# A change to a kernel

A Trainium2 kernel in raw Bass. Each change is traced through the code before it is run; then its result is given, and at the end why.

## The inputs

The reference program's inputs, by name, type and shape:

~~~text
L0_attn_x: float32 [4, 512, 512]
L0_attn_Wq: float32 [512, 512]
L0_attn_Wk: float32 [128, 512]
L0_attn_Wv: float32 [128, 512]
L0_attn_Wo: float32 [512, 512]
L0_ffn_w_fc: float32 [2048, 512]
L0_ffn_w_proj: float32 [512, 2048]
L1_attn_Wq_a: float32 [512, 384]
L1_attn_q_norm_w: float32 [384]
L1_attn_Wq_b: float32 [384, 3072]
L1_attn_Wk_rope: float32 [512, 64]
L1_attn_Wkv_a: float32 [512, 128]
L1_attn_kv_norm_w: float32 [128]
L1_attn_Wkv_b: float32 [128, 4096]
L1_attn_Wo: float32 [2048, 512]
L1_ffn_W1: float32 [7, 512, 512]
L1_ffn_Wg: float32 [7, 512, 512]
L1_ffn_W2: float32 [7, 512, 512]
L1_ffn_Ws1: float32 [512, 512]
L1_ffn_Wsg: float32 [512, 512]
L1_ffn_Ws2: float32 [512, 512]
L1_ffn_gate_w: float32 [512, 7]
L1_ffn_gate_b: float32 [7]
L1_ffn_biases: float32 [7]
~~~

## The kernel

This version passes the check below. Parts that the changes do not touch are left out, as marked.

~~~python
from contextlib import ExitStack, contextmanager
import concourse.bass as bass
import numpy as np
from concourse import mybir
F32 = mybir.dt.float32
F32R = mybir.dt.float32r
ALU = mybir.AluOpType
ACT = mybir.ActivationFunctionType
AX = mybir.AxisListType
P = 128
D = 512
KD = D // P
BATCH, SEQ = 4, 512
TILES = BATCH * SEQ // P
TPB = SEQ // P
# ... lines 16 to 18 left out
    def __init__(self, sem, base=0):
        self.sem, self.base, self.n = sem, base, 0
    def inc(self, instruction, by=1):
        instruction.then_inc(self.sem, by)
        self.n += by
    def wait(self, engine, n=None):
# ... lines 25 to 29 left out
    engine.nop(nofuse=True)
# ... lines 31 to 44 left out
HEADS, GROUPS, HS = 16, 4, 32
PER_GROUP = HEADS // GROUPS
SCORE_OFFSET = [0, 128, 384, 768]
SCORE_COLS = 1280
# ... lines 49 to 55 stand in the diff
        sem = ctx.enter_context(semaphores(nc))
        psum = ctx.enter_context(nc.psum_tensor("a_psum", [P, 8, 512], F32))
        w_hi = sb("a_w_hi", [P, KD, 1280], F32R)
        w_lo = sb("a_w_lo", [P, KD, 1280], F32R)
        WQ, WK, WV, WO = 0, 512, 640, 768
        mask = sb("a_mask", [P, SCORE_COLS])
# ... lines 62 to 73 left out
        masked = sb("a_masked", [P, 2, SCORE_COLS])
        probs = sb("a_probs", [P, 2, SCORE_COLS])
# ... lines 76 to 85 stand in the diff
        weights_lo = sem("a_weights_lo")
# ... lines 87 to 118 left out
        def batches(engine, batch):
            with engine.Fori(0, BATCH - 1) as b:
                batch(b, True)
            batch(BATCH - 1, False)
# ... lines 123 to 128 stand in the diff
                rows = slice(P * k, P * k + P)
# ... lines 130 to 135 stand in the diff
                for g in range(GROUPS):
# ... lines 137 to 142 left out
                for g in range(GROUPS):
                    rows = slice(HS * g, HS * g + HS)
# ... lines 145 to 154 stand in the diff
            pool.memset(v_pad[:], 0.0).then_inc(v_zeroed, 1)
            pool.wait_ge(const_ready, 1)
            with pool.Fori(0, BATCH) as b:
                wait_apart(pool, var_ready, b * TPB + TPB)
                pool.tensor_scalar(ve[:], meanvar[:, :, 1], LN_EPS, None, ALU.add).then_inc(ve_ready, 1)
# ... lines 160 to 162 left out
        def _(act):
            for k in range(KD):
                act.wait_ge(loaded[k], 16 * 4)
                act.activation(w_hi[:, k, :], w_raw[:, k % 2, :], ACT.Copy).then_inc(weights_hi, 1)
# ... lines 167 to 174 left out
            def batch(b, more):
# ... lines 176 to 194 left out
                for s in range(HEADS + 4):
                    if 0 <= s - 2 < HEADS:
                        keep_pt(s - 2)
                    if s < HEADS:
                        if s >= 2:
                            act.wait_ge(turned, b * HEADS + s - 1)
                        for i in range(TPB):
                            act.wait_ge(masked_ready, (b * HEADS + s) * TPB + i + 1)
                            o, n = SCORE_OFFSET[i], P * (i + 1)
                            act.activation(probs[:, s % 2, o:o + n], masked[:, s % 2, o:o + n], ACT.Exp,
                                           bias=low[:, s % 2, i:i + 1], scale=-1.0,
# ... lines 206 to 211 stand in the diff
                    keep_x(b + 1)
            keep_x(0, True)
# ... lines 214 to 224 stand in the diff
                wait_apart(dve, stat_ready, b * TPB + TPB)
                for t in range(TPB):
# ... lines 227 to 232 stand in the diff
            def keep_x_low(b, t):
                dve.wait_ge(xt_hi_ready, b * TPB + (t + 1))
                cols = slice(P * t, P * t + P)
                dve.tensor_tensor(xt_lo[:, :, cols], psum[:, t, :].rearrange("p (k n) -> p k n", k=KD),
                                  xt_hi[:, :, cols].bitcast(F32), ALU.subtract).then_inc(xt_lo_ready, 1)
            def batch(b, more):
                for n, (slot, bank) in enumerate(zip((4, 0, 1, 2, 3), QK_BANKS)):
                    dve.wait_ge(qk_hi_ready, b * 5 + (n + 1))
                    dve.tensor_tensor(qk_lo[:, slot, :], psum[:, bank, :], qk_hi[:, slot, :].bitcast(F32),
                                      ALU.subtract).then_inc(qk_lo_ready, 1)
# ... lines 243 to 265 left out
                def keep_y(g):
                    dve.wait_ge(y_hi_ready, b * GROUPS + g + 1)
                    dve.tensor_tensor(y_lo[:, g, :], psum[:, 6 + g % 2, :], y_hi[:, g, :].bitcast(F32),
                                      ALU.subtract).then_inc(y_lo_ready, 1)
# ... lines 270 to 282 left out
                for t in range(TPB):
                    dve.wait_ge(out_ready, b * TPB + (t + 1))
                    tile = row(x_res, b * TPB + t)
# ... lines 286 to 300 stand in the diff
                    k, (a, c) = chunks[j // 3], ((lhs_hi, rhs_hi), (lhs_hi, rhs_lo), (lhs_lo, rhs_hi))[j % 3]
# ... lines 302 to 307 left out
            def turn_x(b):
                for t in range(TPB):
                    pe.wait_ge(xn_ready, b * TPB + (t + 1))
                    for k in range(KD):
                        ins = pe.transpose(psum[:, t, P * k:P * k + P], xn[:, t, P * k:P * k + P], ident[:])
                    ins.then_inc(xn_turned, 1)
            def batch(b, more):
# ... lines 315 to 320 left out
                def values(t):
                    product(psum[:, V_BANKS[t], P * t:P * t + P], xt(xt_hi, P * t, P), xt(xt_lo, P * t, P),
                            w(w_hi, WV, P), w(w_lo, WV, P), range(KD)).then_inc(projected, 1)
# ... lines 324 to 349 left out
                def mix(h):
# ... lines 351 to 357 left out
                    first = 3 * HS - HS * j
# ... lines 359 to 373 left out
                if more:
                    turn_x(b + 1)
                pe.wait_ge(y_lo_ready, b * GROUPS + GROUPS)
                for t in range(TPB):
# ... lines 378 to 384 stand in the diff
PIECES = 4
Q_MAX = 128.0
BIT_EPS = 1e-6
def tiles_in_steps(engine, step):
# ... lines 389 to 392 left out
            step(j * 2 + (2 + u), u, False, False)
# ... lines 394 to 400 stand in the diff
        sem = ctx.enter_context(semaphores(nc))
        psum = ctx.enter_context(nc.psum_tensor("b_psum", [P, 8, 512], F32))
        FC, PROJ = 0, 1
        TURN_X_BANK, OUT_BANK = 6, 7
# ... lines 405 to 411 stand in the diff
        above = sb("b_above", [P, 2])
# ... lines 413 to 422 left out
        xn = sb("b_xn", [P, 2, D])
# ... lines 424 to 433 left out
        h_scale = sb("b_h_scale", [P, 2, 2])
# ... lines 435 to 441 stand in the diff
        gamma_ready = sem("b_gamma_ready")
        neg_ready = sem("b_neg_ready")
        tern_ready = [sem("b_tern_fc_ready"), sem("b_tern_proj_ready")]
# ... lines 445 to 457 left out
        xq_lo_ready = sem("b_xq_lo_ready")
# ... lines 459 to 475 left out
        added = sem("b_added")
# ... lines 477 to 490 stand in the diff
            pool.memset(minus_half[:], -0.5).then_inc(const_ready, 1)
            pool.wait_ge(const_ready, 2)
            def x_deviation(t, par):
                wait_apart(pool, x_var, t + 1)
                pool.tensor_scalar(x_ve[:, par:par + 1], x_mv[:, par, 1:2], 1.0 + BIT_EPS, BIT_EPS * LN_EPS,
                                   ALU.mult, ALU.add).then_inc(x_ve_ready, 1)
# ... lines 497 to 526 left out
            def step(t, par, first, last):
                nxt = None if last or (isinstance(t, int) and t == TILES - 1) else t + 1
# ... lines 529 to 531 left out
                if not last:
                    h_deviation(t, par)
# ... lines 534 to 546 stand in the diff
                               scale=x_rstd[:, par:par + 1]).then_inc(x_norm, 1)
            def keep_x(t, par):
# ... lines 549 to 551 left out
            def gelu(t, par):
                for s in range(4):
                    act.wait_ge(fc_ready, 4 * t + s + 1)
                    act.activation(h[:, par, 512 * s:512 * s + 512], psum[:, s, :], ACT.Gelu,
                                   scale=gamma[:, FC:FC + 1]).then_inc(gelu_ready, 1)
# ... lines 557 to 560 left out
            def keep_h(t):
                for s in range(4):
                    act.wait_ge(h_turned, 4 * t + s + 1)
                    act.activation(ht_hi[:, 4 * s:4 * s + 4, :],
# ... lines 565 to 573 stand in the diff
                if nxt is not None:
                    normalise_x(nxt, 1 - par)
                if not last:
                    gelu(t, par)
                if not first:
# ... lines 579 to 583 left out
            act.wait_ge(gamma_ready, 3)
            tiles_in_steps(act, step)
# ... lines 586 to 593 stand in the diff
                dve.tensor_scalar(gamma[:, w:w + 1], total, mean, None, ALU.mult).then_inc(gamma_ready, 1)
                dve.tensor_scalar(above[:, w:w + 1], total, 0.5 * mean, 0.5 * BIT_EPS, ALU.mult, ALU.add)\
                   .then_inc(gamma_ready, 1)
# ... lines 597 to 604 stand in the diff
                        dve.wait_ge(tern_ready[1], k)
                    dve.tensor_scalar(negative[:], raw[:, k, :], below[:, w:w + 1], None, ALU.is_lt)\
                       .then_inc(neg_ready, 1)
                    dve.wait_ge(neg_ready, PIECES * w + k + 1)
                    dve.scalar_tensor_tensor(out=tern[w][:, k, :], in0=raw[:, k, :], scalar=above[:, w:w + 1],
                                             in1=negative[:], op0=ALU.is_gt, op1=ALU.subtract)\
                       .then_inc(tern_ready[w], 1)
            def x_variance(t, par):
                dve.bn_stats(x_stats[:, par, :], row(x_res, t)).then_inc(x_stat, 1)
# ... lines 614 to 621 left out
            def keep_x_low(t, par):
                dve.wait_ge(xq_hi_ready, t + 1)
                dve.tensor_tensor(xq_lo[:, par, :, :], psum[:, TURN_X_BANK, :].rearrange("p (k n) -> p k n", k=KD),
                                  xq_hi[:, par, :, :].bitcast(F32), ALU.subtract).then_inc(xq_lo_ready, 1)
# ... lines 626 to 656 left out
            def add(t):
                dve.wait_ge(proj_ready, t + 1)
                dve.scalar_tensor_tensor(out=row(x_res, t), in0=psum[:, OUT_BANK, :], scalar=gamma[:, PROJ:PROJ + 1],
                                         in1=row(x_res, t), op0=ALU.mult, op1=ALU.add).then_inc(added, 1)
# ... lines 661 to 670 stand in the diff
                if nxt is not None:
                    x_variance(nxt, other)
                if not first:
# ... lines 674 to 680 stand in the diff
                if not last:
                    h_variance(t, par)
                if not first:
# ... lines 684 to 689 stand in the diff
        @block.tensor
        def _(pe):
            def total(w):
                pe.wait_ge(const_ready, 2)
                pe.wait_ge(row_summed, w + 1)
                pe.matmul(psum[:, TURN_X_BANK, 0:1], ones[:], row_sum[:, w:w + 1], start=True, stop=True)\
                  .then_inc(total_ready, 1)
            def turn_x(t, par):
                pe.wait_ge(xq_ready, t + 1)
                for k in range(KD):
                    ins = pe.transpose(psum[:, TURN_X_BANK, P * k:P * k + P], xn[:, par, P * k:P * k + P], ident[:])
                ins.then_inc(x_turned, 1)
            def fc(t, par, first):
                pe.wait_ge(xq_lo_ready, t + 1)
# ... lines 704 to 720 left out
            def proj(t, chunks):
                w = tern[PROJ][:, :, :].rearrange("p a (k n) -> p (a k) n", n=D)
                for k in chunks:
                    if k % 4 == 0:
                        pe.wait_ge(ht_lo_ready, 4 * t + k // 4 + 1)
                    for part in (ht_hi, ht_lo):
                        ins = pe.matmul(psum[:, OUT_BANK, :], part[:, k, :], w[:, k, :],
                                        start=k == 0 and part is ht_hi, stop=k == KF - 1 and part is ht_lo)
                if chunks[-1] == KF - 1:
# ... lines 730 to 739 stand in the diff
                if not last:
                    fc(t, par, first)
                if not first:
                    turn_h(t - 1, 1 - par)
                    if isinstance(t, int) and t == 1:
                        pe.wait_ge(tern_ready[PROJ], PIECES)
# ... lines 746 to 753 left out
L_HEADS = 16
Q_LORA, KV_LORA, NOPE, ROPE, D_V = 384, 128, 128, 64, 128
# ... lines 756 to 789 left out
def latent_projections(nc, x_res, ident, lat_hi, lat_lo, v_hi, v_lo, wqa, wkr, norm_w, key_cos, key_sin,
                       first_raw, first_head):
    with ExitStack() as ctx:
        def sb(name, shape, dt=F32):
            return ctx.enter_context(nc.sbuf_tensor(name, shape, dt))
        sem = ctx.enter_context(semaphores(nc))
        psum = ctx.enter_context(nc.psum_tensor("c_psum", [P, 8, 512], F32))
        X_BANK, Q_BANK, KV_BANK, TURN_BANK = 0, 1, 3, 5
        NQ, NKV = Q_LORA, KV_LORA + ROPE
        w_raw = sb("c_w_raw", [P, KD, NQ + NKV])
        w_hi = sb("c_w_hi", [P, KD, NQ + NKV], F32R)
        w_lo = sb("c_w_lo", [P, KD, NQ + NKV], F32R)
        gain = sb("c_gain", [P, Q_LORA + KV_LORA])
# ... lines 803 to 810 left out
        xn = sb("c_xn", [P, 2, D])
# ... lines 812 to 819 left out
        loaded = sem("c_loaded")
        next_loaded = sem("c_next_loaded")
        w_hi_ready = sem("c_w_hi_ready")
        w_lo_ready = sem("c_w_lo_ready")
# ... lines 824 to 856 left out
        def _(sp):
            sp.dma_start(w_raw[:, :, 0:NQ], wqa.rearrange("(k p) n -> p k n", p=P)).then_inc(loaded, 16)
            sp.dma_start(w_raw[:, :, NQ:NQ + NKV], wkr.rearrange("(k p) n -> p k n", p=P)).then_inc(loaded, 16)
            sp.dma_start(gain[:], norm_w).then_inc(loaded, 16)
            sp.dma_start(cosine[:], key_cos).then_inc(loaded, 16)
            sp.dma_start(sine[:], key_sin).then_inc(loaded, 16)
# ... lines 863 to 865 left out
        def _(pool):
            pool.memset(minus_half[:], -0.5).then_inc(const_ready, 1)
            pool.wait_ge(const_ready, 1)
            def deviation(t, par):
                wait_apart(pool, var_ready, t + 1)
                pool.tensor_scalar(ve[:, par:par + 1], mv[:, par, 1:2], LN_EPS, None, ALU.add).then_inc(ve_ready, 1)
# ... lines 872 to 894 left out
        def _(act):
# ... lines 896 to 903 left out
            def mean_squares(t, par, first):
                act.wait_ge(projected, t + 1)
                for which, (bank, n) in enumerate(((Q_BANK, Q_LORA), (KV_BANK, KV_LORA))):
                    if not first:
                        act.wait_ge(squared, 2 * t + which - 1)
                    act.activation(squares[:, which, 0:n], psum[:, bank + par, 0:n], ACT.Square, scale=float(n) ** -0.5,
                                   accum_out=mean_sq[:, par, which:which + 1]).then_inc(squared, 1)
# ... lines 911 to 917 left out
            act.wait_ge(loaded, 16 * 5)
            for k in range(KD):
                act.activation(w_hi[:, k, :], w_raw[:, k, :], ACT.Copy).then_inc(w_hi_ready, 1)
# ... lines 921 to 934 left out
        def _(dve):
            def statistics(t, par):
                dve.bn_stats(stats[:, par, :], row(x_res, t)).then_inc(stat_ready, 1)
                wait_apart(dve, stat_ready, t + 1)
                dve.bn_aggr(mv[:, par, :], stats[:, par, :]).then_inc(var_ready, 1)
            def keep_x_low(t, par):
                dve.wait_ge(xt_hi_ready, t + 1)
                dve.tensor_tensor(xt_lo[:, par, :, :], psum[:, X_BANK, :].rearrange("p (k n) -> p k n", k=KD),
                                  xt_hi[:, par, :, :].bitcast(F32), ALU.subtract).then_inc(xt_lo_ready, 1)
# ... lines 944 to 969 left out
            def keep_latent_low(t, par):
                dve.wait_ge(v_hi_ready, t + 1)
                dve.tensor_tensor(tile(v_lo, t), latent[:, par, Q_LORA:Q_LORA + KV_LORA],
                                  tile(v_hi, t).bitcast(F32), ALU.subtract).then_inc(v_lo_ready, 1)
                dve.wait_ge(lat_hi_ready, t + 1)
                dve.tensor_tensor(lat_lo[:, :, cols(t)], turned_view(), lat_hi[:, :, cols(t)].bitcast(F32),
                                  ALU.subtract).then_inc(lat_lo_ready, 1)
            statistics(0, 0)
            statistics(1, 1)
            for k in range(KD):
                dve.wait_ge(w_hi_ready, k + 1)
                dve.tensor_tensor(w_lo[:, k, :], w_raw[:, k, :], w_hi[:, k, :].bitcast(F32), ALU.subtract)\
                   .then_inc(w_lo_ready, 1)
# ... lines 983 to 997 left out
        def _(pe):
            def turn_x(t, par):
                pe.wait_ge(xn_ready, t + 1)
                for k in range(KD):
                    ins = pe.transpose(psum[:, X_BANK, P * k:P * k + P], xn[:, par, P * k:P * k + P], ident[:])
                ins.then_inc(xn_turned, 1)
# ... lines 1004 to 1036 left out
def latent_attention(nc, x_res, ident, lat_hi, lat_lo, v_hi, v_lo, w_raw, head_w, causal, rotation):
    with ExitStack() as ctx:
        def sb(name, shape, dt=F32):
            return ctx.enter_context(nc.sbuf_tensor(name, shape, dt))
        sem = ctx.enter_context(semaphores(nc))
# ... lines 1042 to 1127 left out
        def _(act):
# ... lines 1129 to 1148 left out
            def step(s):
# ... lines 1150 to 1160 left out
                if begun(n):
                    for i in range(TPB):
# ... lines 1163 to 1165 left out
                        act.activation(part, part, ACT.Exp, bias=low[:, n.off % 2, i:i + 1], scale=-1.0,
                                       accum_out=rowsum[:, n.off % 2, i:i + 1]).then_inc(exp_ready, 1)
# ... lines 1168 to 1182 left out
        def _(dve):
# ... lines 1184 to 1208 left out
            def step(s):
# ... lines 1210 to 1232 left out
                if begun(e):
                    for i, (bank, c, w) in enumerate(PT_COPIES):
                        dve.wait_ge(pt_hi_ready, e.count(3, i + 1))
                        dve.tensor_tensor(pt_lo[:, c:c + w], psum[:, bank, 0:w], pt_hi[:, c:c + w].bitcast(F32),
                                          ALU.subtract).then_inc(pt_lo_ready, 1)
# ... lines 1238 to 1246 left out
                if begun(o):
                    for i, bank in enumerate(L_OUT_BANKS):
                        dve.wait_ge(out_ready, o.count(TPB, i + 1))
                        if started(o, BATCH):
                            dve.wait_ge(added, o.count(TPB, i + 1 - TPB * BATCH))
                        tile = x_res[:, o.b * TPB + i, :]
                        dve.tensor_tensor(tile, psum[:, bank, :], tile, ALU.add).then_inc(added, 1)
                if begun(s):
# ... lines 1255 to 1260 left out
                    dve.tensor_tensor(q_lo[:, s.off % 2, :], psum[:, L_Q_BANK, :], q_hi[:, s.off % 2, :].bitcast(F32),
                                      ALU.subtract).then_inc(q_lo_ready, 1)
                    dve.wait_ge(z_hi_ready, s.count(1, 1))
                    dve.tensor_tensor(z_lo[:, s.off % 2, :], zf[:], z_hi[:, s.off % 2, :].bitcast(F32),
                                      ALU.subtract).then_inc(z_lo_ready, 1)
# ... lines 1266 to 1383 left out
def mixture_of_experts(nc, x_res, ident, weights, gate_w, gate_b, select_b, constants, slot_in, slot_out):
    with ExitStack() as ctx:
        def sb(name, shape, dt=F32):
            return ctx.enter_context(nc.sbuf_tensor(name, shape, dt))
        sem = ctx.enter_context(semaphores(nc))
# ... lines 1389 to 1391 left out
        raw = sb("e_raw", [P, 3, KD, D])
        w_hi = sb("e_w_hi", [P, 2, 3, KD, D], F32R)
        w_lo = sb("e_w_lo", [P, 2, 3, KD, D], F32R)
# ... lines 1395 to 1479 left out
        x_turned = sem("e_x_turned")
# ... lines 1481 to 1486 stand in the diff
        product_ready = sem("e_product_ready")
# ... lines 1488 to 1539 left out
        def _(sp):
# ... lines 1541 to 1548 left out
            sp.wait_ge(xn_stored, 16 * BATCH)
            def load(s):
                if not (isinstance(s, int) and s == 0):
                    sp.wait_ge(x_turned, s)
                sp.dma_start(xs[:], slot_in[bass.ds(s * P, P), :]).then_inc(xs_loaded, 16)
            def store(s):
                sp.wait_ge(ys_ready, s - (HALF - 1))
                sp.dma_start(slot_out[bass.ds((s - HALF) * P, P), :], ys[:]).then_inc(ys_stored, 16)
# ... lines 1557 to 1569 left out
        def _(pool):
            for m in range(3):
                pool.dma_start(raw[:, m], weights[0, m].rearrange("(k p) n -> p k n", p=P)).then_inc(w_loaded[m], 16)
# ... lines 1573 to 1576 left out
            for b in range(BATCH):
# ... lines 1578 to 1580 left out
                pool.tensor_scalar(ve[:], mv[:, :, 1], LN_EPS, None, ALU.add).then_inc(ve_ready, 1)
                pool.wait_ge(ve_ready, b + 1)
# ... lines 1583 to 1591 stand in the diff
            pool.wait_ge(xn_stored, 16 * BATCH)
# ... lines 1593 to 1620 left out
        def _(act):
# ... lines 1622 to 1632 left out
            for b in range(BATCH):
# ... lines 1634 to 1646 left out
                if b < 3:
                    act.wait_ge(w_loaded[b], 16)
                    act.activation(w_hi[:, 0, b], raw[:, b], ACT.Copy).then_inc(w_hi_ready, 1)
# ... lines 1650 to 1655 left out
            def split(n):
                for m in range(3):
                    act.wait_ge(w_loaded[m], n * 16 + 16)
                    act.activation(matrix(w_hi, n, m), raw[:, m], ACT.Copy).then_inc(w_hi_ready, 1)
# ... lines 1660 to 1677 left out
        def _(dve):
# ... lines 1679 to 1687 left out
            dve.tensor_tensor(g_lo[:], g_raw[:], g_hi[:].bitcast(F32), ALU.subtract).then_inc(g_lo_ready, 1)
            def statistics(b):
                for i in range(TPB):
                    dve.bn_stats(stats[:, i, :], x_res[:, TPB * b + i, :]).then_inc(stat_ready, 1)
# ... lines 1692 to 1709 left out
            dve.wait_ge(logits_turned, BATCH)
            made = psum[:, LOGIT_BANK, 0:TILES * EXPERTS].rearrange("p (t e) -> p t e", e=EXPERTS)[:, :, 0:ROUTED]
            done(dve.tensor_reduce(top[:], made, AX.X, ALU.max))
            dve.tensor_tensor(logits[:], made, over_experts(top[:]), ALU.subtract).then_inc(centred_ready, 1)
# ... lines 1714 to 1733 left out
            done(dve.tensor_reduce(total[:, 0, :], proba[:], AX.X, ALU.add))
            done(dve.reciprocal(total[:, 1, :], total[:, 0, :]))
            done(dve.tensor_tensor(proba[:], proba[:], over_experts(total[:, 1, :]), ALU.mult))
            own.inc(dve.memset(nth[:, :, 0:1], 0.0))
# ... lines 1738 to 1747 stand in the diff
            done(dve.tensor_tensor(fills[:], count, full, ALU.is_gt))
            done(dve.tensor_reduce(slots_of[:], fills[:], AX.X, ALU.add))
# ... lines 1750 to 1772 left out
            done(dve.tensor_reduce(turn[:], started[:], AX.X, ALU.add))
            done(dve.tensor_tensor(fresh[:, 0, 1:SLOTS], turn[:, 1:SLOTS], turn[:, 0:SLOTS - 1], ALU.subtract))
            done(dve.memset(fresh[:, 0, 0:1], 0.0))
            done(dve.scalar_tensor_tensor(out=fresh[:, 1, :], in0=turn[:], scalar=1.0, in1=fresh[:, 0, :],
# ... lines 1777 to 1782 stand in the diff
                   .then_inc(xt_lo_ready, 1)
            def split(n):
                for m in range(3):
                    dve.wait_ge(w_hi_ready, n * 3 + (m + 1))
                    dve.tensor_tensor(matrix(w_lo, n, m), raw[:, m], matrix(w_hi, n, m).bitcast(F32), ALU.subtract)\
                       .then_inc(w_lo_ready, 1)
            def combine(s):
# ... lines 1790 to 1793 left out
                for j in range(2):
                    dve.wait_ge(gathered[j], (i + 1) * (16 * TOP_K))
                    tile = x_res[:, bass.ds(i * 2 + j, 1), :].rearrange("p a n -> p (a n)")
                    for c in range(TOP_K):
                        dve.scalar_tensor_tensor(out=tile, in0=rows[:, j, c, :],
                                                 scalar=share_now[:, TOP_K * j + c:TOP_K * j + c + 1], in1=tile,
                                                 op0=ALU.mult, op1=ALU.add).then_inc(combined, 1)
                        dve.wait_ge(combined, i * (2 * TOP_K) + (TOP_K * j + c + 1))
            def step(s, now, before, kind):
# ... lines 1803 to 1808 left out
                if kind in ("first half", "second half"):
                    dve.wait_ge(out_made, s)
                    t = s - 1 if kind == "first half" else s - (LAST_HALF + 1 - HALF)
                    dve.tensor_tensor(row(x_res, t), psum[:, OUT_BANK, :], row(x_res, t), ALU.add).then_inc(added, 1)
# ... lines 1813 to 1823 left out
        def _(pe):
# ... lines 1825 to 1864 left out
            def turn_x(s):
                pe.wait_ge(xs_loaded, s * 16 + 16)
                for k in range(KD):
                    ins = pe.transpose(psum[:, X_BANK, P * k:P * k + P], xs[:, P * k:P * k + P], ident[:])
                ins.then_inc(x_turned, 1)
            def step(s, now, before, kind):
                if now is not None:
                    n = turn_at(pe, s, now)
                    pe.wait_ge(xt_lo_ready, s + 1)
                    pe.wait_ge(w_lo_ready, n * 3 + 2)
# ... lines 1875 to 1881 left out
                if before is not None:
                    n = turn_at(pe, s - 1, before)
                    pe.wait_ge(ht_lo_ready, s)
                    pe.wait_ge(w_lo_ready, n * 3 + 3)
# ... lines 1886 to 1889 left out
                if now is not None:
                    pe.wait_ge(product_ready, s + 1)
                    for k in range(KD):
                        ins = pe.transpose(psum[:, H_BANK, P * k:P * k + P], product[:, P * k:P * k + P], ident[:])
                    ins.then_inc(h_turned, 1)
            pe.wait_ge(gt_lo_ready, TILES)
# ... lines 1896 to 1913 stand in the diff
            def _(pool):
# ... lines 1915 to 1933 stand in the diff
                sp.wait_ge(slots_cleared, 16 * (BATCH + 1))
        early.close()
        with ExitStack() as latents:
            lat_hi = latents.enter_context(nc.sbuf_tensor("lat_hi", [P, SLABS, TOKENS], F32R))
            lat_lo = latents.enter_context(nc.sbuf_tensor("lat_lo", [P, SLABS, TOKENS], F32R))
# ... lines 1939 to 1945 left out
        with nc.Block() as block:
            @block.sync
            def _(sp):
# ... lines 1949 to 1951 left out
                sp.wait_ge(stored, 16 * BATCH)
def window_mask():
# ... lines 1954 to 1956 left out
    m = np.where(seen, 0.0, MASKED).astype(np.float32)
    return np.concatenate([m[P * t:P * t + P, :P * (t + 1)] for t in range(TPB)], axis=1)
def rotary():
    freq = (np.float32(1.0) / np.float32(10000.0) ** (np.arange(0, ROPE, 2, dtype=np.float32) / np.float32(ROPE)))
# ... lines 1961 to 1966 stand in the diff
    e = np.arange(ROUTED)
    c[:, K_EARLIER:K_EARLIER + RANKS] = (e[None, :] < e[:, None]).reshape(-1)
    c[:, K_FILLS:K_FILLS + TILES] = P * np.arange(TILES)
    c[:, K_SLOT:K_SLOT + SLOTS] = np.arange(SLOTS)
    return c
def head_weights(wq_b, wkv_b, wo):
    wq = wq_b.reshape(Q_LORA, L_HEADS, NOPE + ROPE)
# ... lines 1974 to 1979 left out
def kernel(**inputs):
# ... lines 1981 to 1985 left out
    wq = a["L0_attn_Wq"].T.reshape(D, GROUPS, PER_GROUP, HS).transpose(0, 2, 1, 3).reshape(D, D)
    tri = _np.where(_np.arange(P)[None, :] <= _np.arange(P)[:, None], 0.0, MASKED)
    experts = _np.stack([_np.concatenate([a["L1_ffn_" + s][None], a["L1_ffn_" + r], a["L1_ffn_" + s][None]])
                         for r, s in (("W1", "Ws1"), ("Wg", "Wsg"), ("W2", "Ws2"))], axis=1)
    arrays = {
# ... lines 1991 to 1997 stand in the diff
                                   (P, Q_LORA + KV_LORA)),
        "c_cos": cos.reshape(TPB, P, ROPE).transpose(1, 0, 2), "c_sin": sin.reshape(TPB, P, ROPE).transpose(1, 0, 2),
        "c_heads": head_weights(a["L1_attn_Wq_b"], a["L1_attn_Wkv_b"], a["L1_attn_Wo"]),
        "c_causal": _np.concatenate([_np.zeros((P, SEQ - P)), tri], axis=1).astype(_np.float32),
        "c_rotation": _np.concatenate([cos.T, sin.T], axis=0),
# ... lines 2003 to 2016 left out
~~~

## The check

Each version is built for the chip and then run in the instruction-level simulator with its race detector on. The run must end, and the outputs must be finite and agree with the reference within bounds. A version can fail by a data race, a semaphore race, a deadlock, NaN or inf, wrong values, a read of memory that it has not written, or a refusal by the build. The simulator fills memory that was never written with NaN and refuses most reads of bytes that still belong to an earlier tile.

## Change 1, to the kernel above

~~~diff
--- before.py
+++ after.py
@@ -49,7 +49,7 @@
 SCORE_PLACE = [(0, 0), (1, 0), (0, 128), (2, 0)]
 PT_PLACE = [(3, 0), (4, 0), (5, 0), (4, 384)]
 PT_OFFSET = [0, 512, 1024, 896]
-def window_attention(nc, x_res, ident, wq, wk, wv, wo, mask_dram, clear=None):
+def window_attention(nc, x_res, ident, x, identity, wq, wk, wv, wo, mask_dram, next_weights, piece_sum, clear):
     with ExitStack() as ctx:
         def sb(name, shape, dt=F32):
             return ctx.enter_context(nc.sbuf_tensor(name, shape, dt))
@@ -76,10 +76,15 @@
         probs_t = sb("a_probs_t", [P, 2, SCORE_COLS])
         w_raw = masked
         xn = sb("a_xn", [P, TPB, D])
+        flat_xn = xn[:, :, :].rearrange("p t n -> p (t n)")
         low = sb("a_low", [P, 2, TPB])
         rowsum = sb("a_rowsum", [P, 2, TPB])
         rinv = sb("a_rinv", [P, 2, TPB])
         y_hi, y_lo = xt_hi, xt_lo
+        x_first_loaded = sem("a_x_first_loaded")
+        x_rest_loaded = sem("a_x_rest_loaded")
+        piece_loaded = sem("a_piece_loaded")
+        piece_summed = sem("a_piece_summed")
         loaded = [sem(f"a_loaded{k}") for k in range(KD)]
         mask_loaded = sem("a_mask_loaded")
         weights_hi = sem("a_weights_hi")
@@ -123,6 +128,8 @@
         block = ctx.enter_context(nc.Block())
         @block.sync
         def _(sp):
+            sp.dma_start(x_res[:, 0:TPB, :], x[0].rearrange("(t p) n -> p t n", p=P)).then_inc(x_first_loaded, 16)
+            sp.dma_start(ident[:], identity).then_inc(x_first_loaded, 16)
             for k in range(KD):
                 if k >= 2:
                     sp.wait_ge(weights_lo, k - 1)
@@ -130,6 +137,8 @@
                 for w, lo, hi in ((wq, WQ, WK), (wk, WK, WV), (wv, WV, WO), (wo, WO, WO + D)):
                     sp.dma_start(w_raw[:, k % 2, lo:hi], w[rows, :]).then_inc(loaded[k], 16)
             sp.dma_start(mask[:], mask_dram).then_inc(mask_loaded, 16)
+            sp.dma_start(x_res[:, TPB:TILES, :], x[1:BATCH].rearrange("b (t p) n -> p (b t) n", p=P))\
+              .then_inc(x_rest_loaded, 16)
             with sp.Fori(0, BATCH) as b:
                 sp.wait_ge(qk_hi_ready, b * 5 + 1)
                 sp.wait_ge(qk_lo_ready, b * 5 + 1)
@@ -145,10 +154,13 @@
                     for c, part in enumerate((qk_hi, qk_hi, qk_lo)):
                         sp.dma_start(q_stack[HS * c:HS * c + HS, g, :, :].bitcast(F32),
                                      part[rows, 0:4, :].bitcast(F32)).then_inc(q_stacked[g], 16)
-                if clear:
-                    clear(sp, b)
-            if clear:
-                clear(sp, BATCH)
+                for j in range(2):
+                    if j:
+                        sp.wait_ge(piece_summed, b * 2 + 1)
+                    sp.dma_start(flat_xn, next_weights[bass.ds(b * 2 + j, 1)].rearrange("a p n -> p (a n)"))\
+                      .then_inc(piece_loaded, 16)
+                clear(sp, b)
+            clear(sp, BATCH)
         @block.gpsimd
         def _(pool):
             pool.memset(minus_half[:], -0.5).then_inc(const_ready, 1)
@@ -206,6 +218,11 @@
                                            accum_out=rowsum[:, s % 2, i:i + 1]).then_inc(exp_ready, 1)
                     if s == 1:
                         keep_v((2, 3))
+                    if s in (6, 12):
+                        n = (6, 12).index(s)
+                        act.wait_ge(piece_loaded, b * 32 + 16 * (n + 1))
+                        act.activation(flat_xn, flat_xn, ACT.Abs, accum_out=piece_sum[:, bass.ds(b * 2 + n, 1)])\
+                           .then_inc(piece_summed, 1)
                     if s >= PER_GROUP + 3 and (s - 3) % PER_GROUP == 0:
                         keep_y((s - 3) // PER_GROUP - 1)
                 if more:
@@ -214,11 +231,6 @@
             batches(act, batch)
         @block.vector
         def _(dve):
-            for k in range(KD):
-                dve.wait_ge(weights_hi, k + 1)
-                dve.tensor_tensor(w_lo[:, k, :], w_raw[:, k % 2, :], w_hi[:, k, :].bitcast(F32), ALU.subtract)\
-                   .then_inc(weights_lo, 1)
-            dve.wait_ge(mask_loaded, 16)
             def statistics(b):
                 for t in range(TPB):
                     dve.bn_stats(stats[:, t, :], row(x_res, b * TPB + t)).then_inc(stat_ready, 1)
@@ -227,6 +239,8 @@
                     dve.bn_aggr(meanvar[:, t, :], stats[:, t, :]).then_inc(var_ready, 1)
             def normalise_x(b):
                 dve.wait_ge(rstd_ready, b + 1)
+                if not (isinstance(b, int) and b == 0):
+                    dve.wait_ge(piece_summed, b * 2)
                 for t in range(TPB):
                     dve.tensor_scalar(xn[:, t, :], row(x_res, b * TPB + t), meanvar[:, t, 0:1], rstd[:, t:t + 1],
                                       ALU.subtract, ALU.mult).then_inc(xn_ready, 1)
@@ -286,15 +300,21 @@
                     dve.tensor_tensor(tile, psum[:, 4 + t, :], tile, ALU.add).then_inc(added, 1)
                     if more:
                         keep_x_low(b + 1, t)
+            dve.wait_ge(x_first_loaded, 32)
             statistics(0)
             normalise_x(0)
+            for k in range(KD):
+                dve.wait_ge(weights_hi, k + 1)
+                dve.tensor_tensor(w_lo[:, k, :], w_raw[:, k % 2, :], w_hi[:, k, :].bitcast(F32), ALU.subtract)\
+                   .then_inc(weights_lo, 1)
+            dve.wait_ge(mask_loaded, 16)
+            dve.wait_ge(x_rest_loaded, 16)
             for t in range(TPB):
                 keep_x_low(0, t)
             batches(dve, batch)
             dve.wait_ge(added, TILES)
         @block.tensor
         def _(pe):
-            pe.wait_ge(weights_lo, KD)
             def product(out, lhs_hi, lhs_lo, rhs_hi, rhs_lo, chunks):
                 n = 3 * len(chunks)
                 for j in range(n):
@@ -378,7 +398,9 @@
                     product(psum[:, 4 + t, :], lambda k: y_hi[:, k, P * t:P * t + P],
                             lambda k: y_lo[:, k, P * t:P * t + P], w(w_hi, WO, D), w(w_lo, WO, D), range(GROUPS))\
                         .then_inc(out_ready, 1)
+            pe.wait_ge(x_first_loaded, 32)
             turn_x(0)
+            pe.wait_ge(weights_lo, KD)
             batches(pe, batch)
 FF = 4 * D
 KF = FF // P
@@ -394,7 +416,7 @@
     step(TILES - 2, 0, False, False)
     step(TILES - 1, 1, False, False)
     step(TILES, TILES % 2, False, True)
-def ternary_mlp(nc, x_res, ident, w_fc, w_proj):
+def ternary_mlp(nc, x_res, ident, weights, piece_sum):
     with ExitStack() as ctx:
         def sb(name, shape, dt=F32):
             return ctx.enter_context(nc.sbuf_tensor(name, shape, dt))
@@ -405,7 +427,6 @@
         raw = sb("b_raw", [P, PIECES, FF])
         negative = sb("b_negative", [P, FF])
         tern = [sb("b_tern_fc", [P, PIECES, FF], F32R), sb("b_tern_proj", [P, PIECES, FF], F32R)]
-        piece_sum = sb("b_piece_sum", [P, 2, PIECES])
         row_sum = sb("b_row_sum", [P, 2])
         ones = sb("b_ones", [P, P])
         gamma = sb("b_gamma", [P, 2])
@@ -435,7 +456,6 @@
         ht_hi = sb("b_ht_hi", [P, KF, P], F32R)
         ht_lo = sb("b_ht_lo", [P, KF, P], F32R)
         loaded = [sem(f"b_loaded{k}") for k in range(PIECES)]
-        summed = sem("b_summed")
         const_ready = sem("b_const_ready")
         row_summed = sem("b_row_summed")
         total_ready = sem("b_total_ready")
@@ -477,14 +497,11 @@
         block = ctx.enter_context(nc.Block())
         @block.sync
         def _(sp):
-            fc = w_fc.rearrange("(k p) n -> k p n", p=P)
-            proj = w_proj.rearrange("(a k p) n -> a p k n", p=P, k=KF // PIECES)
             for k in range(PIECES):
-                sp.dma_start(raw[:, k, :], fc[k]).then_inc(loaded[k], 16)
+                sp.dma_start(raw[:, k, :], weights[k]).then_inc(loaded[k], 16)
             for k in range(PIECES):
                 sp.wait_ge(tern_ready[FC], k + 1)
-                sp.dma_start(raw[:, k, :].rearrange("p (k n) -> p k n", k=KF // PIECES), proj[k])\
-                  .then_inc(loaded[k], 16)
+                sp.dma_start(raw[:, k, :], weights[PIECES + k]).then_inc(loaded[k], 16)
         @block.gpsimd
         def _(pool):
             pool.memset(ones[:], 1.0).then_inc(const_ready, 1)
@@ -534,13 +551,6 @@
             tiles_in_steps(pool, step)
         @block.scalar
         def _(act):
-            def absolute_sums(w):
-                for k in range(PIECES):
-                    act.wait_ge(loaded[k], 16 * (w + 1))
-                    if w or k:
-                        act.wait_ge(summed, PIECES * w + k)
-                    act.activation(negative[:], raw[:, k, :], ACT.Abs, accum_out=piece_sum[:, w, k:k + 1])\
-                       .then_inc(summed, 1)
             def normalise_x(t, par):
                 act.wait_ge(x_shift_ready, t + 1)
                 act.activation(xn[:, par, :], row(x_res, t), ACT.Identity, bias=x_shift[:, par:par + 1],
@@ -565,9 +575,6 @@
                                    psum[:, 4 + s % 2, :].rearrange("p (k n) -> p k n", k=4), ACT.Copy)\
                        .then_inc(ht_hi_ready, 1)
             normalise_x(0, 0)
-            absolute_sums(FC)
-            act.wait_ge(tern_ready[FC], PIECES)
-            absolute_sums(PROJ)
             keep_x(0, 0)
             def step(t, par, first, last):
                 nxt = None if last or (isinstance(t, int) and t == TILES - 1) else t + 1
@@ -586,8 +593,8 @@
         @block.vector
         def _(dve):
             def thresholds(w):
-                dve.wait_ge(summed, PIECES * (w + 1))
-                dve.tensor_reduce(row_sum[:, w:w + 1], piece_sum[:, w, :], AX.X, ALU.add).then_inc(row_summed, 1)
+                dve.tensor_reduce(row_sum[:, w:w + 1], piece_sum[:, PIECES * w:PIECES * w + PIECES], AX.X, ALU.add)\
+                   .then_inc(row_summed, 1)
                 dve.wait_ge(total_ready, w + 1)
                 mean = 1.0 / (D * FF)
                 total = psum[:, TURN_X_BANK, 0:1]
@@ -597,8 +604,9 @@
                 dve.tensor_scalar(below[:, w:w + 1], total, -0.5 * mean, -0.5 * BIT_EPS, ALU.mult, ALU.add)\
                    .then_inc(gamma_ready, 1)
                 dve.wait_ge(gamma_ready, 3 * (w + 1))
-            def ternary(w):
-                for k in range(PIECES):
+            def ternary(w, pieces):
+                for k in pieces:
+                    dve.wait_ge(loaded[k], 16 * (w + 1))
                     if k or w:
                         dve.wait_ge(tern_ready[0], k if w == 0 else PIECES)
                     if w and k:
@@ -661,10 +669,9 @@
             x_variance(0, 0)
             x_peaks(0, 0)
             thresholds(FC)
-            ternary(FC)
+            thresholds(PROJ)
+            ternary(FC, range(PIECES))
             keep_x_low(0, 0)
-            thresholds(PROJ)
-            ternary(PROJ)
             def step(t, par, first, last):
                 nxt = None if last or (isinstance(t, int) and t == TILES - 1) else t + 1
                 other = 1 - par
@@ -674,7 +681,9 @@
                     h_peaks(t - 1, other)
                 if nxt is not None:
                     x_peaks(nxt, other)
-                if not first:
+                if first:
+                    ternary(PROJ, range(PIECES - 1))
+                else:
                     h_quantise(t - 1, other)
                     if not (isinstance(t, int) and t == 1):
                         add(t - 2)
@@ -684,6 +693,8 @@
                     keep_h_low(t - 1)
                 if nxt is not None:
                     keep_x_low(nxt, other)
+                if first:
+                    ternary(PROJ, (PIECES - 1,))
             tiles_in_steps(dve, step)
             add(TILES - 1)
             dve.wait_ge(added, TILES)
@@ -730,10 +741,9 @@
                     ins.then_inc(proj_ready, 1)
             total(FC)
             pe.wait_ge(gamma_ready, 3)
-            turn_x(0, 0)
-            pe.wait_ge(xq_lo_ready, 1)
             total(PROJ)
             pe.wait_ge(gamma_ready, 6)
+            turn_x(0, 0)
             pe.wait_ge(tern_ready[FC], PIECES)
             def step(t, par, first, last):
                 nxt = None if last or (isinstance(t, int) and t == TILES - 1) else t + 1
@@ -1481,6 +1491,7 @@
         xt_hi_ready = sem("e_xt_hi_ready")
         xt_lo_ready = sem("e_xt_lo_ready")
         w_hi_ready = sem("e_w_hi_ready")
+        first_lo_ready = sem("e_first_lo_ready")
         w_lo_ready = sem("e_w_lo_ready")
         up_made = sem("e_up_made")
         gated_ready = sem("e_gated_ready")
@@ -1583,9 +1594,16 @@
                 if b >= 2:
                     pool.wait_ge(xn_ready, TPB * (b - 1))
                 pool.tensor_tensor(rstd[:, b % 2, :], ve[:], minus_half[:], ALU.pow).then_inc(rstd_ready, 1)
+            for m in range(3):
+                pool.wait_ge(w_hi_ready, m + 1)
+                pool.tensor_tensor(w_lo[:, 0, m], raw[:, m], w_hi[:, 0, m].bitcast(F32), ALU.subtract)\
+                    .then_inc(first_lo_ready, 1)
             def load_weights(n):
                 for m in range(3):
-                    pool.wait_ge(w_lo_ready, n * 3 + (m - 2))
+                    if isinstance(n, int):
+                        pool.wait_ge(first_lo_ready, m + 1)
+                    else:
+                        pool.wait_ge(w_lo_ready, n * 3 + (m - 2))
                     source = weights[bass.ds(n, 1), m].rearrange("a (k p) n -> p (a k) n", p=P)
                     pool.dma_start(raw[:, m], source).then_inc(w_loaded[m], 16)
             load_weights(1)
@@ -1738,10 +1756,6 @@
             for e in range(1, ROUTED):
                 own.wait(dve)
                 own.inc(dve.tensor_tensor(nth[:, :, e:e + 1], nth[:, :, e - 1:e], picks[:, :, e - 1:e], ALU.add))
-            for m in range(3):
-                dve.wait_ge(w_hi_ready, m + 1)
-                dve.tensor_tensor(w_lo[:, 0, m], raw[:, m], w_hi[:, 0, m].bitcast(F32), ALU.subtract)\
-                   .then_inc(w_lo_ready, 1)
             dve.wait_ge(counted, 1)
             full = table[:, K_FILLS:K_FILLS + TILES].unsqueeze(1).broadcast_to([P, ROUTED, TILES])
             count = psum[:, COUNT_BANK, 0:ROUTED].unsqueeze(2).broadcast_to([P, ROUTED, TILES])
@@ -1777,6 +1791,8 @@
                                           op0=ALU.add, op1=ALU.mult))
             dve.tensor_copy(turn_of[:], turn[:]).then_inc(turns_ready, 1)
             dve.tensor_copy(next_of[:], fresh[:, 1, :]).then_inc(turns_ready, 1)
+            dve.wait_ge(first_lo_ready, 3)
+            dve.nop(nofuse=True).then_inc(w_lo_ready, 3)
             def keep_x_low(s):
                 dve.wait_ge(xt_hi_ready, s + 1)
                 dve.tensor_tensor(xt_lo[:], chunks(X_BANK), xt_hi[:].bitcast(F32), ALU.subtract)\
@@ -1896,18 +1912,18 @@
             turn_x(0)
             pe.wait_ge(turns_ready, 2)
             steps(pe, step)
-def program(nc, x, a_wq, a_wk, a_wv, a_wo, a_mask, b_fc, b_proj, c_wqa, c_wkr, c_gain, c_cos, c_sin, c_heads,
+def program(nc, x, a_wq, a_wk, a_wv, a_wo, a_mask, b_weights, c_wqa, c_wkr, c_gain, c_cos, c_sin, c_heads,
             c_causal, c_rotation, d_weights, d_gate_w, d_gate_b, d_select_b, d_constants, identity, out):
     with ExitStack() as ctx:
         x_res = ctx.enter_context(nc.sbuf_tensor("x_res", [P, TILES, D], F32))
         ident = ctx.enter_context(nc.sbuf_tensor("ident", [P, P], F32))
-        x_loaded = ctx.enter_context(nc.semaphore("x_loaded"))
         stored = ctx.enter_context(nc.semaphore("stored"))
         zeroed = ctx.enter_context(nc.semaphore("zeroed"))
         slots_cleared = ctx.enter_context(nc.semaphore("slots_cleared"))
         slot_in = nc.dram_tensor("slot_in", [SLOTS * P, D], F32).ap()
         slot_out = nc.dram_tensor("slot_out", [ROUTED_SLOTS * P, D], F32).ap()
         early = ctx.enter_context(ExitStack())
+        piece_sum = early.enter_context(nc.sbuf_tensor("piece_sum", [P, 2 * PIECES], F32))
         zeros = early.enter_context(nc.sbuf_tensor("zeros", [P, D // 2], F32))
         with nc.Block() as block:
             @block.gpsimd
@@ -1915,19 +1931,15 @@
                 pool.memset(zeros[:], 0.0).then_inc(zeroed, 1)
             @block.sync
             def _(sp):
-                for b in range(BATCH):
-                    sp.dma_start(x_res[:, TPB * b:TPB * b + TPB, :], x[b].rearrange("(t p) n -> p t n", p=P))\
-                      .then_inc(x_loaded, 16)
-                sp.dma_start(ident[:], identity).then_inc(x_loaded, 16)
                 sp.wait_ge(zeroed, 1)
-                sp.wait_ge(x_loaded, 16 * (BATCH + 1))
         each = ROUTED_SLOTS // BATCH
         def clear_slots(sp, b):
             n = each if not isinstance(b, int) else ROUTED_SLOTS - BATCH * each
             rows = slot_in[bass.ds(b * (each * P) + HALF * P, n * P), :].rearrange("(p r) (a m) -> p (r a) m", p=P, a=2)
             sp.dma_start(rows, zeros[:].unsqueeze(1).broadcast_to([P, 2 * n, D // 2])).then_inc(slots_cleared, 16)
-        window_attention(nc, x_res, ident, a_wq, a_wk, a_wv, a_wo, a_mask, clear_slots)
-        ternary_mlp(nc, x_res, ident, b_fc, b_proj)
+        window_attention(nc, x_res, ident, x, identity, a_wq, a_wk, a_wv, a_wo, a_mask, b_weights, piece_sum,
+                         clear_slots)
+        ternary_mlp(nc, x_res, ident, b_weights, piece_sum)
         with nc.Block() as block:
             @block.sync
             def _(sp):
@@ -1961,6 +1973,10 @@
     angle = np.outer(np.arange(SEQ, dtype=np.float32), freq.astype(np.float32)).astype(np.float32)
     c, s = np.cos(angle), np.sin(angle)
     return np.concatenate([c, c], axis=1), np.concatenate([-s, s], axis=1)
+def ternary_pieces(w_fc, w_proj):
+    fc = w_fc.T.reshape(PIECES, P, FF)
+    proj = w_proj.T.reshape(PIECES, KF // PIECES, P, D).transpose(0, 2, 1, 3).reshape(PIECES, P, FF)
+    return np.concatenate([fc, proj])
 def slot_constants():
     c = np.zeros((P, K_COLS), np.float32)
     c[:, K_BEFORE:K_BEFORE + P] = np.arange(P)[:, None] < np.arange(P)[None, :]
@@ -1991,7 +2007,7 @@
         "x": a["L0_attn_x"],
         "a_wq": wq, "a_wk": a["L0_attn_Wk"].T, "a_wv": a["L0_attn_Wv"].T, "a_wo": a["L0_attn_Wo"].T,
         "a_mask": window_mask(),
-        "b_fc": a["L0_ffn_w_fc"].T, "b_proj": a["L0_ffn_w_proj"].T,
+        "b_weights": ternary_pieces(a["L0_ffn_w_fc"], a["L0_ffn_w_proj"]),
         "c_wqa": a["L1_attn_Wq_a"],
         "c_wkr": _np.concatenate([a["L1_attn_Wkv_a"], a["L1_attn_Wk_rope"]], axis=1),
         "c_gain": _np.broadcast_to(_np.concatenate([a["L1_attn_q_norm_w"], a["L1_attn_kv_norm_w"]]),
~~~

### Trace

1. The diff, hunk by hunk.
 - `window_attention` takes `x`, `identity`, `next_weights`, `piece_sum` and `clear`.
 - `flat_xn`, a 2-D view of `xn`, and four semaphores appear.
 - SP loads `x_res[:, 0:TPB]` and `ident` (`x_first_loaded`), then weights, mask and `x_res[:, TPB:TILES]` (`x_rest_loaded`). Each trip adds two piece loads into `flat_xn`, before `clear`.
 - ACT adds an in-place Abs of `flat_xn` at s = 6 and 12, into `piece_sum`.
 - DVE moves the `w_lo` loop behind `normalise_x(0)`, and `normalise_x` gains a `piece_summed` wait.
 - PE moves `weights_lo` behind `turn_x(0)`.
 - `ternary_mlp` loses `absolute_sums`, `summed` and the local `piece_sum`. Both thresholds come first, and `ternary(PROJ)` moves into the first step.
 - Experts: `w_lo[:, 0, m]` moves from DVE to Pool, with `first_lo_ready` and a DVE nop of +3.
 - `program` drops the x load; the host builds `b_weights`.

2. Shapes. `xn` is [128, 4, 512], so `flat_xn` is [128, 2048]. `next_weights[bass.ds(b * 2 + j, 1)]` from [8, 128, 2048] becomes [128, 2048], which matches. `x[1:BATCH]` has 12 (b t) rows at a uniform stride of 128·512, matching `x_res[:, 4:16, :]`. The host reshapes reproduce the old `"(k p) n -> k p n"` and `"(a k p) n -> a p k n"` layouts. FC owns pieces 0–3 and PROJ 4–7, as the reduce slices them. `b_weights` stands in the same dict place as its argument.

3. Who now guards the first reads of `x_res` and `ident`? DVE has `dve.wait_ge(x_first_loaded, 32)` before `statistics(0)`, and PE the same before `turn_x(0)`. Two DMAs share the semaphore, but 32 is their full sum, so no partial count can pass. Tiles 4–15 are covered by `x_rest_loaded, 16` before `batches(dve, batch)`.

4. Does the startup order close a cycle? SP's k = 2 load waits `weights_lo` 1. That needs DVE past `normalise_x(0)`, hence `rstd_ready`. Pool makes `ve` for the variance, and its `minus_half` points to the power being on Pool too (lines 160 to 162 are left out). Pool waits only for constants, variance and its own `ve_ready`. ACT's blocked `w_hi` k = 2 therefore does not hold `rstd`. `turn_x(0)` touches banks 0–3, `xn` and `ident` only; products still follow `pe.wait_ge(weights_lo, KD)`.

5. Can piece 0 of batch b land in `xn` while PE still transposes it? SP has passed `qk_hi_ready` at b*5+1 or more. The first slot, 4, is a full-bank projection, resting on `xt` and so on `xn_turned`. For b = 0 that is all four tiles. Transposes complete in program order, as the Trainium skill's TensorE page states, so the last one's increment covers the earlier ones.

6. Piece counts.
 - b = 0: load 0 brings `piece_loaded` to 16; ACT at s = 6 waits 16 and makes `piece_summed` 1. SP waits 1, and load 1 brings 32. ACT at s = 12 waits 32 and makes 2.
 - b = 1: `normalise_x(1)` waits 2 before writing `xn`; the loads then reach 48 and 64.
 - b = 3: ACT waits 112 and 128; SP waits 7; the final sum is 8.
 Only one load is in flight at a time, so increments cannot mix. In-place Abs followed by the next load is ordered by SP's wait. `piece_sum` columns 0..7 are each written once.

7. Could DVE's new wait deadlock? `normalise_x(b + 1)` needs `piece_summed` 2(b+1), produced by ACT at s = 12 after its exps of head 12, which need `masked_ready` from DVE. If DVE called it before masking head 12, the two would block. The call site is in left-out lines (243 to 265 or 270 to 282). PE's matching `turn_x(b + 1)` comes after the mixes, which fits a late call but does not prove it. This remains open.

8. Does SP's stall starve anything? Its wait for b*2+1 follows all `q_stack` copies of the trip; after it come only piece 1, `clear` and the next trip. ACT at s = 6 needs piece 0, issued earlier. No cycle appears in printed lines.

9. Is `piece_sum` complete when `thresholds` reads it with no wait? Nothing waits for `piece_summed` 8 itself. ACT at s = 12 is followed on the same engine by later exps and `keep_y` groups. The skill calls ScalarE strict FIFO. DVE's `keep_y` waits `y_hi_ready`, and PE's outputs and `dve.wait_ge(added, TILES)` follow before the block ends. The read therefore lies behind later ACT completions and the block boundary. Whether the semaphore helper wants a direct wait is in left-out lines.

10. MLP bank 6. `total(FC)` writes it, DVE reads it and reaches `gamma_ready` 3; PE waits 3, and `total(PROJ)` writes. DVE reaches 6, PE waits 6, and then `turn_x(0, 0)` overwrites. The removed `xq_lo_ready, 1` wait had kept `total(PROJ)` off the turned x; that hazard is gone with the reorder. `fc(0)` still waits `xq_lo_ready` 1 ahead of the next turn. `ones` is covered by `const_ready` 2.

11. `raw` and `negative`. ACT no longer touches either. `ternary` waits `loaded[k]` at 16, and SP reloads after `tern_ready[FC]` k+1; PROJ waits 32. For w = 1, k = 3 it waits `tern_ready[0]` 4 and `tern_ready[1]` 3, then `neg_ready` 8: the same sequence split in two.

12. Does PROJ inside step 0 block the pipeline? DVE does `x_peaks(1)`, pieces 0–2, `h_variance(0)`, `keep_x_low(1)`, then piece 3. `fc(0)` and `gelu(0)` need only FC. PE's `tern_ready[PROJ]` wait comes at t = 1, after `fc(1)` and `turn_h(0)`. `fc(1)` needs `keep_x_low(1)`, ahead of piece 3. DVE reaches piece 3 without PE's step-1 wait, so the chain runs forward.

13. Experts. Pool waits `w_hi_ready` m+1, made by ACT in batches 0..2; Pool has finished all four `rstd` by then. Operands are SBUF, legal for GpSimd. `load_weights(1)` waits `first_lo_ready` m+1, which covers Pool's read of `raw`, and ACT's read through `w_hi_ready`. The nop is a sequencer instruction, and its increment does not show completion of earlier DVE work that DVE has not waited for. Here it needs to carry only Pool's work, already waited by `first_lo_ready, 3`. `w_lo_ready` still has one incrementing engine, so PE's n*3+2 counts hold. Any other integer `load_weights` call would be in left-out lines.

14. Weighing. The printed counts close everywhere. The riskiest new access is the piece DMA into `xn`, closed by the `qk_hi_ready` chain, by SP's `piece_summed` wait and by `dve.wait_ge(piece_summed, b * 2)`. What remains is the unseen DVE call site (a deadlock if early) and the last `piece_summed` increment without its own wait. The forecast is a pass.

Verdict before the run: it passes the check (chance of passing: 77 in 100).

### Result

The version passed the check.

## Why change 1 passed

A near version failed with a semaphore race:

~~~text
SemaphoreRace: DVE (I-11291) increments semaphore 132:e_w_lo_ready from 3 to 4 and is not ordered after Pool (I-10419)'s wait for it >= 3, which can be met by Pool (I-10413) (incremented it to 3) and also by this update: on hardware the wait may pass after either.
~~~

From that version to this one (the hunks that bear on the fault; 4 others are left out):

~~~diff
--- before.py
+++ after.py
@@ -1489,4 +1492,5 @@
         xt_lo_ready = sem("e_xt_lo_ready")
         w_hi_ready = sem("e_w_hi_ready")
+        first_lo_ready = sem("e_first_lo_ready")
         w_lo_ready = sem("e_w_lo_ready")
         up_made = sem("e_up_made")
@@ -1594,8 +1598,11 @@
                 pool.wait_ge(w_hi_ready, m + 1)
                 pool.tensor_tensor(w_lo[:, 0, m], raw[:, m], w_hi[:, 0, m].bitcast(F32), ALU.subtract)\
-                    .then_inc(w_lo_ready, 1)
+                    .then_inc(first_lo_ready, 1)
             def load_weights(n):
                 for m in range(3):
-                    pool.wait_ge(w_lo_ready, n * 3 + (m - 2))
+                    if isinstance(n, int):
+                        pool.wait_ge(first_lo_ready, m + 1)
+                    else:
+                        pool.wait_ge(w_lo_ready, n * 3 + (m - 2))
                     source = weights[bass.ds(n, 1), m].rearrange("a (k p) n -> p (a k) n", p=P)
                     pool.dma_start(raw[:, m], source).then_inc(w_loaded[m], 16)
@@ -1785,4 +1792,6 @@
             dve.tensor_copy(turn_of[:], turn[:]).then_inc(turns_ready, 1)
             dve.tensor_copy(next_of[:], fresh[:, 1, :]).then_inc(turns_ready, 1)
+            dve.wait_ge(first_lo_ready, 3)
+            dve.nop(nofuse=True).then_inc(w_lo_ready, 3)
             def keep_x_low(s):
                 dve.wait_ge(xt_hi_ready, s + 1)
~~~

The easiest place to break was the hand-over of `w_lo` for expert 0 from DVE to Pool. In the near version Pool's three subtractions incremented `w_lo_ready`, and `split` on DVE increments it too. `load_weights(1)` waited for 1, 2 and 3. DVE's first `split(1)` subtraction waits `w_hi_ready` 4. ACT makes that count from matrix 0 once its load has reached 32 on `w_loaded[0]`, and that load was issued after the wait for 1. Nothing put DVE's increment behind Pool's wait for 3, or behind all the increments that this wait counts.

The message names this: DVE (I-11291) moves the count from 3 to 4, unordered after Pool (I-10419)'s wait, which Pool (I-10413) is meant to meet. The rule is the message's own: a wait must not be one that either of two unordered increments can meet.

Here Pool's subtractions increment `first_lo_ready`, and the integer call waits `pool.wait_ge(first_lo_ready, m + 1)`, a count only Pool raises. DVE waits `first_lo_ready, 3` and then adds 3 to `w_lo_ready` in its own order ahead of every `split`. In the printed lines, every increment of `w_lo_ready` now comes from DVE, so later waits such as 4, 5 and 6 for n = 2 have one source, and PE's `n * 3 + 2` and `n * 3 + 3` still count correctly.

The trace in hindsight. The forecast was right. Step 13 decided it: `load_weights(1)` waits `first_lo_ready`, and "`w_lo_ready` still has one incrementing engine". It drew from this only that PE's counts hold and did not ask what Pool's wait for 3 would meet if both engines incremented; the last step named the piece DMA as the riskiest access instead.

Step 7's open doubt, the DVE call site of `normalise_x(b + 1)` in left-out lines, is settled for the simulator: no deadlock. So is step 9's, the read of `piece_sum` with no wait for `piece_summed` 8. Steps 4 and 13 also leaned on left-out lines. A chip run is not run.

To carry over. When some increments of a semaphore move to another engine, check every wait on it for a count that a later increment from the old engine could also reach without being ordered after that wait or after the increments that it counts; a separate semaphore, passed on by the engine that does the remaining increments, keeps one source per count.
